# A change to a kernel

A Trainium2 kernel in raw Bass. Each change is traced through the code before it is run; then its result is given, and at the end why.

## The inputs

From the reference program:

~~~python
kernel_name = 'mk_seq_postln_d1_jaxref_r4_9f0d09'
~~~

The reference program's inputs, by name, type and shape:

~~~text
L0_attn_query: float32 [16, 512, 256]
L0_attn_wq: float32 [256, 256]
L0_attn_wk: float32 [256, 256]
L0_attn_wv: float32 [256, 256]
L0_attn_wo: float32 [256, 256]
L0_attn_Aq: float32 [256, 8]
L0_attn_Bq: float32 [8, 256]
L0_attn_Av: float32 [256, 8]
L0_attn_Bv: float32 [8, 256]
L0_ffn_W_exp: float32 [256, 1024]
L0_ffn_b_exp: float32 [1024]
L0_ffn_up_weights: float32 [10, 512, 2, 2]
L0_ffn_up_bias: float32 [1024]
L0_ffn_down_weights: float32 [10, 512, 2, 2]
L0_ffn_W_con: float32 [1024, 256]
L0_ffn_b_con: float32 [256]
L0_ffn_down_bias: float32 [256]
~~~

## The kernel

This version passes the check below. Parts that the changes do not touch are left out, as marked.

~~~python
import concourse.bass as bass
from concourse import mybir
from contextlib import ExitStack
FP32 = mybir.dt.float32
BF16 = mybir.dt.bfloat16
F32R = mybir.dt.float32r
ALU = mybir.AluOpType
ACT = mybir.ActivationFunctionType
AX = mybir.AxisListType
B, T, D = 16, 512, 256
H, DH = 16, 16
HID = 1024
P = 128
NT = T // P
KD = D // P
NHT = HID // P
GH = 4
NG = H // GH
UG = 5
NU = NG * UG
LEAD = 8
R = 8
NPART = 3
PRODUCTS = [(0, 0), (1, 0), (2, 0), (0, 1), (1, 1), (0, 2)]
NK = len(PRODUCTS) * DH
EPS = 1e-5
LORA = 4.0
SCALE = 0.25
STAGES_IN = 7
STAGES_X = 3
NPAIR = HID // 2
DMA = 16
def pos(tile):
    return (tile + NT - 1) % NT
def spread(when, kind, first, per):
    return [(when, first + k, kind, sum(per[:k]), c) for k, c in enumerate(per)]
SETUP_UNITS = (
# ... lines 38 to 40 left out
    [(0, t, "BD", 5 + t, 1) for t in range(9)] +
    [(0, 6, "EL", 0, 1), (0, 9, "EL", 1, 1)] + spread(0, "UM", 7, [1] * NHT) +
    [(0, 15, "ZL", 0, 1)] + spread(0, "XU", 15, [2, 2, 2, 3, 3]) + [(1, 0, "XB", 0, 1)] + spread(1, "UT", 1, [1] * 4) +
    spread(1, "XD", 0, [2, 2] + [1] * 8) + spread(1, "DM", 12, [2] * 4))
def steps(i, static):
    out = []
    def put(kind, b, n=0, top=B):
        if not static or 0 <= b < top:
            out.append((kind, b, n))
    def setup(when, kind, n=0):
        if static and i == when:
            out.append((kind, 0, n))
    first = {0: ("QK", i + 1, 0), 1: ("QK", i + 1, 1), 2: ("QK", i + 1, 2), 3: ("QK", i + 1, 3),
             4: ("W2", i - 2, 0), 5: ("W2", i - 2, 1), 6: ("W2", i - 2, 2), 8: ("W2", i - 2, 3),
             9: ("V", i + 1, 0), 11: ("WO", i - 1, 0), 12: ("WO", i - 1, 1), 13: ("V", i + 1, 1),
             15: ("XT", i - 1, 1), 16: ("W1", i - 1, 1), 17: ("W1", i - 1, 3),
             18: ("W1", i - 1, 5), 19: ("W1", i - 1, 7)}
    second = {14: ("XT", i - 1, 0), 15: ("W1", i - 1, 0), 16: ("W1", i - 1, 2),
              17: ("W1", i - 1, 4), 18: ("W1", i - 1, 6)}
    third = {3: ("MT", i, 1), 7: ("MT", i, 2), 12: ("MT", i, 3), 18: ("MT", i + 1, 0)}
    for t in range(NU):
        g, u = t // UG, t % UG
        if t == 0:
            put("OE", i - 1, 2)
            put("RAW", i - 1, 2)
        if t == 5:
            put("OE", i - 1, 3)
            put("VC", i)
            put("RAW", i - 1, 3)
            put("SMOC", i - 1, 1)
        if t == 10:
            put("OE", i, 0)
            put("RAW", i, 0)
        if t == 15:
            put("OE", i, 1)
            put("RAW", i, 1)
        if t == 14:
            put("LNB", i - 1, 0)
        put("ST", i, t)
        if t in first:
            put(*first[t])
        if t + LEAD < NU:
            put("S", i, t + LEAD)
        else:
            put("S", i + 1, t + LEAD - NU)
        if t in second:
            put(*second[t])
        if u >= 1:
            if g == 0:
                put("PV", i - 1, 4 * (NG - 1) + u - 1)
            else:
                put("PV", i, 4 * (g - 1) + u - 1)
        if t in third:
            put(*third[t])
            put("MROW", third[t][1], third[t][2])
        if t == 0:
            put("ON", i - 1, 0)
            put("GE", i - 2)
        if t == 8:
            put("RB", i - 1, 1)
        if t % UG == 3:
            put("FILL", *[(i, 3), (i + 1, 0), (i + 1, 1), (i + 1, 2)][g])
        for n in range(2):
            if t == 4 * n + 1:
                put("ROPE", i + 1, n)
                put("PART0", i + 1, n)
            if t == 4 * n + 2:
                put("RES1", i + 1, n)
                put("PART1", i + 1, n)
            if t == 4 * n + 3:
                put("PART2", i + 1, n)
                put("QKW", i + 1, n)
        if t == 7:
            put("RCP", i - 1, 1)
            put("REC", i - 1, 1)
        if t == 9:
            put("ON", i - 1, 1)
            put("LNA", i - 2, 1)
            put("XRES", i - 1)
        if t == 11:
            put("LNB", i - 2, 1)
            put("OUT", i - 2)
        if t == 12:
            put("LNA", i - 1, 0)
        if t == 14:
            put("XTL", i + 2, 0, B + 1)
        if t == 16:
            put("SMOC", i, 0)
        if t == 17:
            put("RCP", i, 0)
            put("REC", i, 0)
            put("XHI", i + 2, 0, B + 1)
        if t == 18:
            put("XLO", i + 2, 0, B + 1)
        if t == 19:
            put("RB", i, 0)
        put("SEL", i, t)
        for when, at, kind, n, count in SETUP_UNITS:
            if t == at:
                for k in range(n, n + count):
                    setup(when, kind, k)
    return out
PER = {"QK": 4, "V": 2, "MT": NG, "WO": 2, "XT": KD, "W1": NHT, "W2": NT, "UM": NHT, "UT": 4, "DM": NHT}
def layer(nc, xT_d, x_d, wqk_d, wv_d, lora_d, wo_d, wexpT_d, upin_d, dnin_d, wx_d, bx_d, wcon_d,
          bout_d, cs_d, ident_d, mask_d, out_d):
    ctx = ExitStack()
    with ctx:
        def sb(name, shape, dt=FP32):
            return ctx.enter_context(nc.sbuf_tensor(name, shape, dt))
        def pb(name, shape, dt=FP32):
            return ctx.enter_context(nc.psum_tensor(name, shape, dt))
        def sem(name):
            return ctx.enter_context(nc.semaphore(name))
        q_st = sb("q_st", [P, H, T], BF16)
        k_st = sb("k_st", [P, H, T], BF16)
        pT = sb("pT", [P, 2, UG, 2 * T])
        xT_hi = sb("xT_hi", [P, KD, T], F32R)
        xT_lo = sb("xT_lo", [P, KD, T], F32R)
        cs = sb("cs", [P, 2, T])
        rope_in = sb("rope_in", [P, 4, T])
        rot = sb("rot", [P, 2, T])
        parts = sb("parts", [P, NPART, 2, T], BF16)
        v_new = sb("v_new", [P, NT, D])
        v_aug = sb("v_aug", [P, NT, H, 2 * DH])
        o_raw = sb("o_raw", [P, T])
        o_c = sb("o_c", [P, 2, T])
        r_b = sb("r_b", [P, 2, T])
        s_m = sb("s_m", [64, 64])
        r_m = sb("r_m", [64, 64])
        x_res = sb("x_res", [P, NT, D])
        x1 = sb("x1", [P, NT, D])
        x1T_hi = sb("x1T_hi", [P, KD, T], F32R)
        x1T_lo = sb("x1T_lo", [P, KD, T], F32R)
        gact = sb("gact", [P, NHT, T])
        y = sb("y", [P, NT, D])
        m_raw = sb("m_raw", [P, NT, GH])
# ... lines 177 to 185 left out
        wo = sb("wo", [P, KD, D])
        w2 = sb("w2", [P, NHT, D])
        bias_out = sb("bias_out", [P, D])
        gbias = sb("gbias", [P, NHT])
        ident = sb("ident", [P, P])
        identb = sb("identb", [P, P], BF16)
# ... lines 192 to 197 left out
        w_x = sb("w_x", [P, 2, STAGES_X, 4, 4])
        b_x = sb("b_x", [P, 2, NHT])
        b_t = sb("b_t", [P, 2, 4])
        b_u = sb("b_u", [P, 2, 4])
        ga = gact[:, :, :].rearrange("p a c -> p (a c)")
        mat = [[ga[:, (2 * k + j) * HID:(2 * k + j + 1) * HID] for j in range(2)]
               for k in range(2)]
# ... lines 205 to 216 left out
        half_up = (y, x_res)
        tile_up = [half_up[t // 4][:, t % 4, :] for t in range(NHT)]
        tile_dn = [ga[:, t * D:(t + 1) * D] for t in range(NHT)]
        xT = r_b
        ps_t = pb("ps_t", [P, 2, 2 * T])
        ps_s = pb("ps_s", [P, 2 * T])
        ps_o = pb("ps_o", [P, T])
        ps_m = pb("ps_m", [P, T])
        ps_mb = ps_m[:, :].bitcast(BF16)
        qk_scr = nc.dram_tensor("qk_scr", (B, 2, NPART * DH, H, T), BF16, kind="Internal").ap()
        o_scr = nc.dram_tensor("o_scr", (B, NG, P, T), FP32, kind="Internal").ap()
        m_scr = nc.dram_tensor("m_scr", (B, NG, NPART * GH, T), BF16, kind="Internal").ap()
        r_scr = nc.dram_tensor("r_scr", (B, 2, 8, T), FP32, kind="Internal").ap()
        xT_in = sem("xT_in")
        xres_in = sem("xres_in")
        st_done, exp_done, mask_done = sem("st_done"), sem("exp_done"), sem("mask_done")
        s_done, max_done, msplit = sem("s_done"), sem("max_done"), sem("msplit")
        pv_done, o_evac, raw_out = sem("pv_done"), sem("o_evac"), sem("raw_out")
        sm_in, oc_in, rcp_done, rec_out = sem("sm_in"), sem("oc_in"), sem("rcp_done"), sem("rec_out")
        rb_in, on_done = sem("rb_in"), sem("on_done")
        xh_done, xl_done, x1h_done = sem("xT_hi_done"), sem("xT_lo_done"), sem("x1T_hi_done")
        mrow_out, mrow_in = sem("mrow_out"), sem("mrow_in")
        done = {k: sem(f"{k}_done") for k in PER}
        evac = {k: sem(f"{k}_evac") for k in PER}
        rope_done, p1_done, p2_done = sem("rope_done"), sem("p1_done"), sem("p2_done")
        r1_done, p3_done, qk_out = sem("r1_done"), sem("p3_done"), sem("qk_out")
        fill = [sem(f"fill{g}") for g in range(NG)]
        vcopy = sem("vcopy")
        st6 = [sem("ln1_stats"), sem("ln2_stats")]
        mv2 = [sem("ln1_mv"), sem("ln2_mv")]
        ve1 = [sem("ln1_ve"), sem("ln2_ve")]
        pw1 = [sem("ln1_pow"), sem("ln2_pow")]
        lnd = [sem("ln1_done"), sem("ln2_done")]
        x1b_done, gelu_done, out_sent = sem("x1b_done"), sem("gelu_done"), sem("out_sent")
        c_in, w_in, wx_in, c_ready = sem("c_in"), sem("w_in"), sem("wx_in"), sem("c_ready")
        lo_in, cs_in, wz_in = sem("lora_in"), sem("cos_in"), sem("w_con_in")
        we_in = [sem(f"w_exp{k}_in") for k in range(2)]
        lora_mm, lora_add = sem("lora_mm"), sem("lora_add")
        win_in = [[sem(f"{w}_w{half}_in") for half in range(2)] for w in ("up", "down")]
        bf = [sem("up_stage"), sem("down_stage")]
        bx = [sem("up_cross"), sem("down_cross")]
        bb = sem("bias_stage")
        w_hi, w_lo = sem("w_hi"), sem("w_lo")
        w1h_done = sem("w1_hi_done")
        pool_c = sem("pool_c")
        passed = {nc.sync: sem("sp_passed"), nc.vector: sem("dve_passed"), nc.gpsimd: sem("pool_passed")}
        FILLN = 9 * DMA
        N_WX = 2
        block = ctx.enter_context(nc.Block())
        def each(eng, one):
            for i in (-1, 0, 1, 2):
                for s in steps(i, True):
                    one(s)
            with eng.Fori(3, B - 1) as i:
                for s in steps(i, False):
                    one(s)
            for i in (B - 1, B, B + 1):
                for s in steps(i, True):
                    one(s)
        def wait(eng, s, value):
            if isinstance(value, int) and value <= 0:
                return
            eng.wait_ge(s, value)
        def hold(eng, s, value):
            if isinstance(value, int):
                wait(eng, s, value)
            else:
                eng.wait_ge(s, value)
                eng.sem_inc(passed[eng], 1)
        @block.sync
        def _(sp):
            sp.dma_start(lora, lora_d).then_inc(lo_in, DMA)
            sp.dma_start(xT[:, :, :], xT_d[0, :, :].rearrange("(k p) t -> p k t", p=P))\
              .then_inc(xT_in, DMA)
            sp.dma_start(cs[:, :, :], cs_d).then_inc(cs_in, DMA)
            sp.dma_start(ident[:, :], ident_d).then_inc(c_in, DMA)
            sp.dma_start(mask, mask_d).then_inc(c_in, DMA)
            sp.dma_start(wo[:, :, :], wo_d.rearrange("(k p) c -> p k c", p=P)).then_inc(c_in, DMA)
            sp.dma_start(w_x[:, :, :, :, :], wx_d).then_inc(wx_in, DMA)
            sp.dma_start(b_x[:, :, :], bx_d).then_inc(wx_in, DMA)
            sp.dma_start(b_out, bout_d.partition_broadcast(P)).then_inc(c_in, DMA)
            def one(step):
                kind, b, n = step
# ... lines 300 to 304 left out
                elif kind == "XRES":
                    hold(sp, evac["W2"], NT * b)
                    if isinstance(b, int) and b == 0:
                        sp.wait_ge(done["UT"], 4)
                    sp.dma_start(x_res[:, :, :], x_d[b, :, :].rearrange("(a p) c -> p a c", p=P))\
# ... lines 310 to 315 left out
                elif kind == "ZL":
                    sp.wait_ge(done["UM"], NHT)
                    sp.dma_start(ga[:, 0:NHT * D].rearrange("p (b c) -> p b c", b=NHT),
                                 wcon_d.rearrange("(b p) c -> p b c", p=P)).then_inc(wz_in, DMA)
                elif kind == "QKW":
                    hold(sp, p3_done, 2 * b + n + 1)
                    sp.dma_start(qk_scr[b, n, :, :, :].rearrange("(e i) h t -> (i h) e t", i=8),
                                 parts[:, :, :, :].rearrange("p a e t -> p (a e) t"))\
                      .then_inc(qk_out, DMA)
                elif kind == "FILL":
                    hold(sp, qk_out, 2 * DMA * (b + 1))
                    hold(sp, st_done, NU * (b - 1) + UG * (n + 1))
                    hs = slice(GH * n, GH * n + GH)
                    for first, rows in ((0, 3), (3, 2), (5, 1)):
# ... lines 330 to 335 left out
                elif kind == "MROW":
                    hold(sp, evac["MT"], NG * b + n + 1)
                    sp.dma_start(m_scr[b, n, :, :], m_row[:, :]).then_inc(mrow_out, DMA)
                    hold(sp, mrow_out, DMA * (NG * b + n + 1))
# ... lines 340 to 358 left out
                    hold(sp, rec_out, DMA * (2 * b + n + 1))
                    hold(sp, on_done, 2 * b)
                    if n == 0:
                        hold(sp, xl_done, min(b + 3, B + 1) if isinstance(b, int) else b + 3)
                    sp.dma_start(r_b[:, n, :],
                                 r_scr[b, n, :, :].unsqueeze(1).broadcast_to([8, DH, T]))\
                      .then_inc(rb_in, DMA)
                elif kind == "OUT":
                    hold(sp, lnd[1], b + 1)
                    sp.dma_start(out_d[b, :, :].rearrange("(a p) c -> p a c", p=P), y[:, :, :])\
                      .then_inc(out_sent, DMA)
            each(sp, one)
            sp.wait_ge(out_sent, DMA * B)
        @block.tensor
        def _(pe):
            pe.wait_ge(lo_in, DMA)
            for n in range(2 * KD):
                w, k = n // KD, n % KD
                if n:
                    pe.wait_ge(lora_add, n)
                pe.matmul(ps_m[:, 0:D], lora[:, w, k * P:(k + 1) * P], lora[:, 2 + w, :],
                          start=True, stop=True).then_inc(lora_mm, 1)
            pe.wait_ge(lora_add, 2 * KD)
            pe.wait_ge(w_lo, 2)
            def mm3(out, w, x):
                n = len(w[0])
                for j, (a, c) in enumerate(((0, 0), (0, 1), (1, 0))):
                    for k in range(n):
                        mm = pe.matmul(out, w[a][k], x[c][k], start=(j == 0 and k == 0),
                                       stop=(j == 2 and k == n - 1))
                return mm
            last = [None]
            def one(step):
                kind, b, n = step
                if kind in PER:
                    if last[0]:
                        k0, b0, n0 = last[0]
                        wait(pe, evac[k0], PER[k0] * b0 + n0 + 1)
                    last[0] = step
                if kind == "QK":
                    pe.wait_ge(xl_done, b + 1)
                    mm = mm3(ps_m[:, :],
                             [[w[:, k, n * P:(n + 1) * P] for k in range(KD)] for w in (wqk_hi, wqk_lo)],
                             [[x[:, k, :] for k in range(KD)] for x in (xT_hi, xT_lo)])
                    mm.then_inc(done["QK"], 1)
                elif kind == "V":
                    for j in range(2):
                        ts = slice((2 * n + j) * P, (2 * n + j + 1) * P)
                        mm = mm3(ps_m[:, j * D:(j + 1) * D],
                                 [[x[:, k, ts] for k in range(KD)] for x in (xT_hi, xT_lo)],
                                 [[w[:, k, :] for k in range(KD)] for w in (wv_hi, wv_lo)])
                    mm.then_inc(done["V"], 1)
                elif kind == "S":
                    g, u = n // UG, n % UG
                    if u == 0:
                        pe.wait_ge(fill[g], FILLN * (b + 1))
                    wait(pe, max_done, NU * b + n)
                    def s_mm(off, qt, k0, k1, start):
                        h = hd
                        return pe.matmul(ps_s[:, off:off + (k1 - k0)],
                                         q_st[0:NK, h, pos(qt) * P:(pos(qt) + 1) * P],
                                         k_st[0:NK, h, k0:k1], start=start, stop=False,
                                         skip_group_check=True)
                    def s_mask(o, cols):
                        m = maskb[:, 0:P] if cols == P else \
                            maskb[:, :].rearrange("p (a c) -> p a c", a=2)
                        return pe.matmul(o, identb[:, :], m, start=False, stop=True,
                                         skip_group_check=True)
                    def pairs(bank):
                        return ps_s[:, bank * T:(bank + 1) * T].rearrange("p (a c) -> p a c", a=2)
                    if u < GH:
                        hd = GH * g + u
                        s_mm(0, 3, 0, T, True)
                        s_mask(ps_s[:, 2 * P:3 * P], P)
                        s_mm(T, 2, 0, 2 * P, True)
                        s_mm(T + 2 * P, 2, 3 * P, T, False)
                        s_mm(T + 3 * P, 0, 3 * P, T, False)
# ... lines 436 to 444 left out
                elif kind == "ST":
                    g, u = n // UG, n % UG
                    if u == 0:
                        pe.wait_ge(mrow_in, DMA * (NG * b + g + 1))
                    wait(pe, exp_done, NU * b + n - 1)
                    dst = ps_t[:, n % 2, :]
                    def t_mm(off, h, kt, q0, q1, start):
                        return pe.matmul(dst[:, off:off + (q1 - q0)],
                                         k_st[0:NK + NPART, h, pos(kt) * P:(pos(kt) + 1) * P],
                                         q_st[0:NK + NPART, h, q0:q1], start=start, stop=True,
                                         skip_group_check=True)
# ... lines 456 to 471 left out
                elif kind == "PV":
                    g, c = n // 4, n % 4
                    if c == 0:
                        pe.wait_ge(vcopy, b + 1)
                        wait(pe, o_evac, NG * b + g)
                        pe.wait_ge(mask_done, NU * b + UG * g + GH)
                    if c == 3:
                        pe.wait_ge(mask_done, NU * b + UG * g + UG)
                    kt, q0, q1, off = [(0, 0, T, 0), (1, 0, 3 * P, T + P), (3, 2 * P, 3 * P, T),
                                       (2, P, 3 * P, None)][c]
                    for j in range(GH):
                        src = pT[:, g % 2, j, off:off + q1 - q0] if off is not None else \
                            pT[:, g % 2, GH, 2 * P * j:2 * P * (j + 1)]
                        mm = pe.matmul(ps_o[32 * j:32 * j + 32, q0:q1],
# ... lines 486 to 489 left out
                elif kind == "WO":
                    pe.wait_ge(on_done, 2 * b + 2)
                    for j in range(2):
                        t = 2 * n + j
                        for k in range(KD):
                            mm = pe.matmul(ps_m[:, j * D:(j + 1) * D], o_c[:, k, t * P:(t + 1) * P],
                                           wo[:, k, :], start=(k == 0), stop=(k == KD - 1))
                    mm.then_inc(done["WO"], 1)
                elif kind == "XT":
                    pe.wait_ge(lnd[0], b + 1)
                    for t in range(NT):
                        mm = pe.transpose(ps_m[:, t * P:(t + 1) * P], x1[:, t, n * P:(n + 1) * P],
                                          ident[:, :])
                    mm.then_inc(done["XT"], 1)
                elif kind == "W1":
                    if n == 0:
                        pe.wait_ge(evac["XT"], 2 * b + 2)
                    mm = mm3(ps_m[:, :],
                             [[w[:, k, n * P:(n + 1) * P] for k in range(KD)] for w in (w1_hi, w1_lo)],
                             [[x[:, k, :] for k in range(KD)] for x in (x1T_hi, x1T_lo)])
                    mm.then_inc(done["W1"], 1)
                elif kind == "W2":
                    if n == 0:
                        pe.wait_ge(gelu_done, b + 1)
                    for k in range(NHT):
                        mm = pe.matmul(ps_m[:, 0:D], gact[:, k, n * P:(n + 1) * P], w2[:, k, :],
                                       start=(k == 0), stop=(k == NHT - 1))
                    mm.then_inc(done["W2"], 1)
                elif kind == "UM":
# ... lines 519 to 523 left out
                    m_up = mat[0][STAGES_IN % 2][:, n * P:(n + 1) * P]
                    pe.matmul(ps_m[:, 0:D], m_up, tile_up[n], start=True, stop=True)
                    pe.matmul(ps_m[:, D:D + 1], m_up, b_x[:, 0, n:n + 1], start=False, stop=True,
                              skip_group_check=True).then_inc(done["UM"], 1)
                elif kind == "UT":
# ... lines 529 to 531 left out
                    for t in range(4):
                        mm = pe.transpose(ps_m[:, t * P:(t + 1) * P],
                                          tile_up[4 * half + t][:, k * P:(k + 1) * P], ident[:, :])
                    mm.then_inc(done["UT"], 1)
                elif kind == "DM":
                    if n == 0:
                        pe.wait_ge(bf[1], 6 * STAGES_IN + 1)
                        pe.wait_ge(bx[1], 12 * 4)
                    pe.matmul(ps_m[:, 0:D], mat[1][STAGES_IN % 2][:, n * P:(n + 1) * P], tile_dn[n],
                              start=True, stop=True).then_inc(done["DM"], 1)
            for i in (-1, 0, 1, 2):
                for s in steps(i, True):
                    one(s)
            with pe.Fori(3, B - 1) as i:
                last[0] = ("W1", i - 2, NHT - 1)
                for s in steps(i, False):
                    one(s)
            last[0] = ("W1", B - 3, NHT - 1)
            for i in (B - 1, B, B + 1):
                for s in steps(i, True):
                    one(s)
        @block.scalar
        def _(act):
# ... lines 555 to 566 left out
            def one(step):
                kind, b, n = step
                if kind == "ST":
                    g, u = n // UG, n % UG
                    act.wait_ge(st_done, NU * b + n + 1)
                    if u == 0:
                        wait(act, pv_done, NG * b + g - 1)
                    act.activation(pT[:, g % 2, u, :], ps_t[:, n % 2, :], ACT.Exp, scale=SCALE)\
                       .then_inc(exp_done, 1)
                elif kind == "OE":
                    act.wait_ge(pv_done, NG * b + n + 1)
                    wait(act, raw_out, DMA * (NG * b + n))
                    act.activation(o_raw[:, :], ps_o[:, :], ACT.Copy).then_inc(o_evac, 1)
                elif kind == "V":
                    act.wait_ge(done["V"], 2 * b + n + 1)
                    wait(act, vcopy, b)
                    act.activation(v_new[:, 2 * n:2 * n + 2, :].rearrange("p a c -> p (a c)"),
                                   ps_m[:, :], ACT.Copy).then_inc(evac["V"], 1)
                elif kind == "VC":
                    wait(act, pv_done, NG * b)
                    act.wait_ge(evac["V"], 2 * b + 2)
                    act.wait_ge(pool_c, 1)
                    act.activation(v_aug[:, :, :, 0:DH],
                                   v_new[:, :, :].rearrange("p a (h d) -> p a h d", h=H), ACT.Copy)\
                       .then_inc(vcopy, 1)
                elif kind == "MT":
                    act.wait_ge(done["MT"], NG * b + n + 1)
                    wait(act, mrow_out, DMA * (NG * b + n))
                    act.activation(m_row[:, :], ps_mb[0:NPART * GH, 0:T], ACT.Copy)\
                       .then_inc(evac["MT"], 1)
                elif kind == "PART0":
                    act.wait_ge(rope_done, 2 * b + n + 1)
                    wait(act, qk_out, DMA * (2 * b + n))
                    act.activation(parts[:, 0, :, :], rot[:, :, :], ACT.Copy).then_inc(p1_done, 1)
                elif kind == "PART1":
                    act.wait_ge(r1_done, 2 * b + n + 1)
                    act.activation(parts[:, 1, :, :], rot[:, :, :], ACT.Copy).then_inc(p2_done, 1)
                elif kind == "XT":
                    act.wait_ge(done["XT"], 2 * b + n + 1)
                    wait(act, done["W1"], NHT * b)
                    act.activation(x1T_hi[:, n, :], ps_m[:, :], ACT.Copy).then_inc(x1h_done, 1)
                elif kind == "UT":
                    k, half = n // 2, n % 2
                    act.wait_ge(done["UT"], n + 1)
                    act.activation(w1_hi[:, k, T * half:T * (half + 1)], ps_m[:, :], ACT.Copy)\
                       .then_inc(w1h_done, 1)
                elif kind == "XHI":
                    act.wait_ge(xT_in, DMA * (b + 1))
                    act.wait_ge(done["QK"], 4 * b)
                    act.wait_ge(done["V"], 2 * b)
                    act.activation(xT_hi[:, :, :], xT[:, :, :], ACT.Copy).then_inc(xh_done, 1)
                elif kind == "W1" and n % 2 == 0:
                    act.wait_ge(done["W1"], NHT * b + n + 1)
                    act.activation(gact[:, n, :], ps_m[:, :], ACT.Identity, bias=gbias[:, n:n + 1])\
                       .then_inc(evac["W1"], 1)
                elif kind == "GE":
                    act.wait_ge(evac["W1"], NHT * (b + 1))
                    act.activation(gact[:, :, :], gact[:, :, :], ACT.Gelu).then_inc(gelu_done, 1)
                elif kind == "BU" and n + 2 < 2 * STAGES_IN:
                    act.wait_ge(bf[0], 3 * n + 3)
                    act.dma_start(win[0][n % 2],
                                  upin_d[n // 2 + 1, HID * (n % 2):HID * (n % 2 + 1)]
                                  .partition_broadcast(P)).then_inc(win_in[0][n % 2], DMA)
            each(act, one)
        @block.vector
        def _(dve):
            dve.memset(k_st[96:P, :, :], 1.0).then_inc(c_ready, 1)
            dve.wait_ge(w_in, 2 * DMA)
            for n in range(2 * KD):
                dst = (wqk, wv)[n // KD][:, n % KD, 0:D]
                dve.wait_ge(lora_mm, n + 1)
                dve.scalar_tensor_tensor(out=dst, in0=ps_m[:, 0:D], scalar=LORA, in1=dst,
                                         op0=ALU.mult, op1=ALU.add).then_inc(lora_add, 1)
            dve.wait_ge(xh_done, 1)
            dve.tensor_tensor(xT_lo[:, :, :], xT[:, :, :], xT_hi[:, :, :].bitcast(FP32), ALU.subtract)\
               .then_inc(xl_done, 1)
            for n, (lo, w, hi) in enumerate(((wqk_lo, wqk, wqk_hi), (wv_lo, wv, wv_hi))):
                dve.wait_ge(w_hi, n + 1)
                dve.tensor_tensor(lo[:, :, :], w, hi[:, :, :].bitcast(FP32), ALU.subtract).then_inc(w_lo, 1)
            dve.wait_ge(c_in, DMA * 4)
            dve.tensor_tensor(bias_out[:, :], b_out[:, 1, :], b_out[:, 0, :], ALU.add).then_inc(c_ready, 1)
            dve.tensor_copy(identb[:, :], ident[:, :]).then_inc(c_ready, 1)
            dve.tensor_copy(maskb[:, :], mask).then_inc(c_ready, 1)
            dve.tensor_copy(mat[0][0].rearrange("p (b c) -> p b c", b=NHT),
                            ident[:, :].unsqueeze(1).broadcast_to([P, NHT, P])).then_inc(bf[0], 1)
            dve.wait_ge(cs_in, DMA)
            def one(step):
                kind, b, n = step
                if kind == "S":
                    g, u = n // UG, n % UG
                    dve.wait_ge(s_done, NU * b + n + 1)
                    if u < GH:
                        for off, cols, qt in ((0, T, 3), (T, 3 * P, 2), (T + 3 * P, P, 0)):
                            ins = dve.tensor_reduce(m_raw[:, pos(qt), u:u + 1], ps_s[:, off:off + cols],
                                                    AX.X, ALU.max, negate=True)
                        ins.then_inc(max_done, 1)
                    else:
# ... lines 664 to 667 left out
                        dve.wait_ge(max_done, NU * b + n + 1)
                        wait(dve, done["MT"], NG * b + g)
                        dve.tensor_copy(m_part[:, :, 0, :], m_raw[:, :, :]).then_inc(msplit, 1)
                        dve.wait_ge(msplit, c0 + 1)
# ... lines 672 to 678 left out
                elif kind == "QK":
                    dve.wait_ge(done["QK"], 4 * b + n + 1)
                    if n % 2 == 0:
                        wait(dve, rope_done, 2 * b + n // 2)
                    a, c = ((0, 0), (1, 1)) if n % 2 == 0 else ((2, 1), (3, 0))
                    dve.tensor_tensor(rope_in[:, a[0], :], ps_m[:, :], cs[:, a[1], :], ALU.mult)
                    dve.tensor_tensor(rope_in[:, c[0], :], ps_m[:, :], cs[:, c[1], :], ALU.mult)\
                       .then_inc(evac["QK"], 1)
                elif kind == "RES1":
                    dve.wait_ge(p1_done, 2 * b + n + 1)
                    dve.tensor_tensor(rot[:, :, :], rot[:, :, :], parts[:, 0, :, :], ALU.subtract)\
                       .then_inc(r1_done, 1)
                elif kind == "PART2":
                    dve.wait_ge(p2_done, 2 * b + n + 1)
                    dve.tensor_tensor(parts[:, 2, :, :], rot[:, :, :], parts[:, 1, :, :],
                                      ALU.subtract).then_inc(p3_done, 1)
                elif kind == "XLO":
                    dve.wait_ge(xh_done, b + 1)
                    dve.tensor_tensor(xT_lo[:, :, :], xT[:, :, :], xT_hi[:, :, :].bitcast(FP32), ALU.subtract)\
                       .then_inc(xl_done, 1)
                elif kind == "XT":
                    dve.wait_ge(x1h_done, 2 * b + n + 1)
                    dve.tensor_tensor(x1T_lo[:, n, :], ps_m[:, :], x1T_hi[:, n, :].bitcast(FP32),
                                      ALU.subtract).then_inc(evac["XT"], 1)
                elif kind == "RCP":
                    dve.wait_ge(sm_in, DMA * (2 * b + n + 1))
                    wait(dve, rec_out, DMA * (2 * b + n))
                    dve.reciprocal(r_m[:, :], s_m[:, :]).then_inc(rcp_done, 1)
                elif kind == "WO":
                    dve.wait_ge(done["WO"], 2 * b + n + 1)
                    if n == 0:
                        dve.wait_ge(xres_in, DMA * (b + 1))
                        if isinstance(b, int) and b == 0:
                            dve.wait_ge(bx[1], 12 * 4)
                        wait(dve, x1b_done, b)
                        wait(dve, done["XT"], 2 * b)
                    dve.tensor_tensor(x1[:, 2 * n:2 * n + 2, :].rearrange("p a c -> p (a c)"),
                                      ps_m[:, :],
                                      x_res[:, 2 * n:2 * n + 2, :].rearrange("p a c -> p (a c)"),
                                      ALU.add).then_inc(evac["WO"], 1)
                elif kind == "W1" and n % 2:
                    dve.wait_ge(done["W1"], NHT * b + n + 1)
                    dve.tensor_scalar(gact[:, n, :], ps_m[:, :], gbias[:, n:n + 1], None, ALU.add)\
                       .then_inc(evac["W1"], 1)
                elif kind == "W2":
                    dve.wait_ge(done["W2"], NT * b + n + 1)
                    if n == 0:
                        dve.wait_ge(x1b_done, b + 1)
                        wait(dve, out_sent, DMA * b)
                    dve.tensor_tensor(y[:, n, :], ps_m[:, 0:D], x_res[:, n, :], ALU.add)\
                       .then_inc(evac["W2"], 1)
                elif kind == "LNA":
                    src = (x1, y)[n]
                    dve.wait_ge((evac["WO"], evac["W2"])[n], (2, NT)[n] * (b + 1))
                    for t in range(NT):
                        ins = dve.bn_stats(stats[:, n, t, :], src[:, t, :])
                    ins.then_inc(st6[n], 1)
                    hold(dve, st6[n], b + 1)
                    for t in range(NT):
                        ins = dve.bn_aggr(mv[:, n, t, :], stats[:, n, t, :])
                    ins.then_inc(mv2[n], 1)
                    dve.wait_ge(mv2[n], b + 1)
                    dve.tensor_scalar(ve[:, n, :], mv[:, n, :, 1], EPS, None, ALU.add)\
                       .then_inc(ve1[n], 1)
                elif kind == "LNB":
                    src = (x1, y)[n]
                    dve.wait_ge(pw1[n], b + 1)
                    for t in range(NT):
                        ins = dve.tensor_scalar(src[:, t, :], src[:, t, :], mv[:, n, t, 0:1],
                                                rstd[:, n, t:t + 1], ALU.subtract, ALU.mult)
                    ins.then_inc(lnd[n], 1)
                elif kind == "BU":
                    butterfly_in(dve, 0, n, mat[0], win[0], win_in[0], bf[0], tmp_v)
                elif kind == "UM":
                    dve.wait_ge(done["UM"], n + 1)
                    dve.tensor_copy(b_x[:, 0, n:n + 1], ps_m[:, D:D + 1]).then_inc(bb, 1)
                    dve.tensor_copy(tile_up[n], ps_m[:, 0:D]).then_inc(evac["UM"], 1)
                elif kind == "UT":
                    k, half = n // 2, n % 2
                    cols = slice(T * half, T * (half + 1))
                    dve.wait_ge(w1h_done, n + 1)
                    dve.tensor_tensor(w1_lo[:, k, cols], ps_m[:, :], w1_hi[:, k, cols].bitcast(FP32),
                                      ALU.subtract).then_inc(evac["UT"], 1)
                elif kind == "DM":
                    dve.wait_ge(done["DM"], n + 1)
                    dve.tensor_copy(w2[:, n, :], ps_m[:, 0:D]).then_inc(evac["DM"], 1)
                elif kind in ("XU", "XD"):
                    k = int(kind == "XD")
                    if k and n == 0:
                        dve.wait_ge(wz_in, DMA)
                    elif n == 0:
                        dve.wait_ge(evac["UM"], NHT)
                    stage = n // 4 if k == 0 else STAGES_X - 1 - n // 4
                    cross(dve, (tile_up, tile_dn)[k], w_x[:, k, :, :, :], stage, n % 4, tmp_x, bx[k], 4 * n)
                elif kind == "XB":
                    dve.wait_ge(bb, NHT)
                    c = NHT
                    for st in range(STAGES_X):
                        pairs = b_x[:, 0, :].rearrange("p (n x k) -> p n x k", x=2, k=2 ** st)
# ... lines 778 to 785 left out
                        for half in range(2):
                            dve.tensor_tensor(pairs[:, :, half, :],
                                              b_t[:, half, :].rearrange("p (n k) -> p n k", k=2 ** st),
                                              b_u[:, half, :].rearrange("p (n k) -> p n k", k=2 ** st),
                                              ALU.add).then_inc(bb, 1)
                            c += 1
                        dve.wait_ge(bb, c)
                    dve.tensor_tensor(gbias[:, :], b_x[:, 1, :], b_x[:, 0, :], ALU.add).then_inc(c_ready, 1)
                    dve.wait_ge(c_ready, 5)
            each(dve, one)
        @block.gpsimd
        def _(pool):
# ... lines 798 to 803 left out
            pool.wait_ge(c_in, DMA * 4)
            pool.tensor_copy(mat[1][0].rearrange("p (b c) -> p b c", b=NHT),
                             ident[:, :].unsqueeze(1).broadcast_to([P, NHT, P])).then_inc(bf[1], 1)
            def one(step):
                kind, b, n = step
                if kind == "SEL":
                    g, u = n // UG, n % UG
                    hold(pool, exp_done, NU * b + n + 1)
                    if u < GH:
# ... lines 813 to 818 left out
                elif kind == "ROPE":
                    pool.wait_ge(evac["QK"], 4 * b + 2 * n + 2)
                    wait(pool, p3_done, 2 * b + n)
                    pool.tensor_tensor(rot[:, 0, :], rope_in[:, 0, :], rope_in[:, 2, :], ALU.subtract)
                    pool.tensor_tensor(rot[:, 1, :], rope_in[:, 1, :], rope_in[:, 3, :], ALU.add)\
                        .then_inc(rope_done, 1)
                elif kind == "ON":
                    pool.wait_ge(rb_in, DMA * (2 * b + n + 1))
                    pool.wait_ge(oc_in, DMA * (2 * b + n + 1))
                    pool.tensor_tensor(o_c[:, n, :], o_c[:, n, :], r_b[:, n, :], ALU.mult)\
                        .then_inc(on_done, 1)
                elif kind == "LNA":
                    pool.wait_ge(ve1[n], b + 1)
                    pool.tensor_tensor(rstd[:, n, :], ve[:, n, :], mhalf[:, :], ALU.pow)\
                        .then_inc(pw1[n], 1)
                elif kind == "LNB" and n == 0:
                    pool.wait_ge(lnd[0], b + 1)
                    pool.wait_ge(c_ready, 4)
                    pool.tensor_tensor(x_res[:, :, :], x1[:, :, :],
                                       bias_out[:, :].unsqueeze(1).broadcast_to([P, NT, D]), ALU.add)\
                        .then_inc(x1b_done, 1)
                elif kind == "BD":
# ... lines 841 to 846 left out
def butterfly_in(eng, which, m, mat, w, w_in, count, tmp):
# ... lines 848 to 860 left out
    eng.tensor_tensor(dst[:, :, half, :], t[:, 0, :].rearrange("p (n k) -> p n k", k=size),
                      t[:, 1, :].rearrange("p (n k) -> p n k", k=size), ALU.add).then_inc(count, 1)
def cross(eng, tiles, w, st, p, tmp, count, n):
    size = 2 ** st
    a = (p // size) * 2 * size + p % size
    first, second = tiles[a], tiles[a + size]
    if n:
        eng.wait_ge(count, n)
    eng.tensor_scalar(tmp[:, 0, :], second, w[:, st, 1, p:p + 1], None, ALU.mult).then_inc(count, 1)
    eng.tensor_scalar(tmp[:, 1, :], first, w[:, st, 2, p:p + 1], None, ALU.mult).then_inc(count, 1)
    eng.wait_ge(count, n + 2)
    eng.scalar_tensor_tensor(out=first, in0=first, scalar=w[:, st, 0, p:p + 1], in1=tmp[:, 0, :],
                             op0=ALU.mult, op1=ALU.add).then_inc(count, 1)
    eng.scalar_tensor_tensor(out=second, in0=second, scalar=w[:, st, 3, p:p + 1], in1=tmp[:, 1, :],
                             op0=ALU.mult, op1=ALU.add).then_inc(count, 1)
def kernel(**inputs):
    import numpy as np
    import concourse.bacc as bacc
    from concourse.bass_utils import run_bass_kernel_spmd as run
    def inp(name):
        return np.asarray(inputs["L0_" + name])
# ... lines 882 to 890 left out
    def stage_weights(w, turned):
        w = w.reshape(w.shape[0], NPAIR, 4).transpose(0, 2, 1)
        return w[:, [0, 2, 1, 3]] if turned else w
    up, down = stage_weights(inp("ffn_up_weights"), False), stage_weights(inp("ffn_down_weights"), True)
    def across(w):
        return w[STAGES_IN:].reshape(STAGES_X, 4, 4, P).transpose(3, 0, 1, 2)
    i = np.arange(0, DH, 2, dtype=np.float32) / DH
    theta = order.astype(np.float32)[:, None] / np.float32(10000.0) ** i[None, :]
    theta = np.repeat(theta.T.astype(np.float64), H, axis=0)
    tri = np.where(np.arange(P)[None, :] > np.arange(P)[:, None], np.float32(-1e30), np.float32(0))
    arrays = {
        "xT": xT,
# ... lines 903 to 910 left out
        "wx": np.stack([across(up), across(down)], axis=1),
        "bx": np.stack([inp("ffn_b_exp").reshape(NHT, P).T, inp("ffn_up_bias").reshape(NHT, P).T], axis=1),
        "wcon": inp("ffn_W_con"),
        "bout": np.stack([inp("ffn_b_con"), inp("ffn_down_bias")]),
# ... lines 915 to 920 left out
    for name in arrays:
        arrays[name] = np.ascontiguousarray(arrays[name])
        a = arrays[name]
        args.append(nc.dram_tensor(f"in_{name}", a.shape, mybir.dt.from_np(a.dtype), kind="ExternalInput").ap())
    args.append(nc.dram_tensor("out_0", (B, T, D), FP32, kind="ExternalOutput").ap())
# ... lines 926 to 930 left out
~~~

## The check

Each version is built for the chip and then run in the instruction-level simulator with its race detector on. The run must end, and the outputs must be finite and agree with the reference within bounds. A version can fail by a data race, a semaphore race, a deadlock, NaN or inf, wrong values, a read of memory that it has not written, or a refusal by the build. The simulator fills memory that was never written with NaN and refuses most reads of bytes that still belong to an earlier tile.

## Change 1, to the kernel above

~~~diff
--- before.py
+++ after.py
@@ -94,27 +94,29 @@
             put(*third[t])
             put("MROW", third[t][1], third[t][2])
         if t == 0:
-            put("ON", i - 1, 0)
             put("GE", i - 2)
-        if t == 8:
+        if t == 7:
             put("RB", i - 1, 1)
-        if t % UG == 3:
-            put("FILL", *[(i, 3), (i + 1, 0), (i + 1, 1), (i + 1, 2)][g])
         for n in range(2):
             if t == 4 * n + 1:
                 put("ROPE", i + 1, n)
+            if t == 4 * n + 2:
                 put("PART0", i + 1, n)
-            if t == 4 * n + 2:
+            if t == 3 * n + 3:
                 put("RES1", i + 1, n)
+            if t == 4 * n + 3:
                 put("PART1", i + 1, n)
-            if t == 4 * n + 3:
+            if t == 4 * n + 4:
                 put("PART2", i + 1, n)
                 put("QKW", i + 1, n)
-        if t == 7:
+        if t % UG == 3:
+            put("FILL", *[(i, 3), (i + 1, 0), (i + 1, 1), (i + 1, 2)][g])
+        if t == 6:
             put("RCP", i - 1, 1)
             put("REC", i - 1, 1)
+        if t == 8:
+            put("ON", i - 1, 1)
         if t == 9:
-            put("ON", i - 1, 1)
             put("LNA", i - 2, 1)
             put("XRES", i - 1)
         if t == 11:
@@ -135,6 +137,8 @@
         if t == 19:
             put("RB", i, 0)
         put("SEL", i, t)
+        if t == 2:
+            put("ON", i - 1, 0)
         for when, at, kind, n, count in SETUP_UNITS:
             if t == at:
                 for k in range(n, n + count):
@@ -258,6 +262,7 @@
         bb = sem("bias_stage")
         w_hi, w_lo = sem("w_hi"), sem("w_lo")
         w1h_done = sem("w1_hi_done")
+        w1_act = sem("W1_evac_act")
         pool_c = sem("pool_c")
         passed = {nc.sync: sem("sp_passed"), nc.vector: sem("dve_passed"), nc.gpsimd: sem("pool_passed")}
         FILLN = 9 * DMA
@@ -394,6 +399,8 @@
                     if last[0]:
                         k0, b0, n0 = last[0]
                         wait(pe, evac[k0], PER[k0] * b0 + n0 + 1)
+                        if k0 == "W1":
+                            wait(pe, w1_act, NHT * b0 + n0 + 1)
                     last[0] = step
                 if kind == "QK":
                     pe.wait_ge(xl_done, b + 1)
@@ -615,12 +622,13 @@
                     act.wait_ge(done["QK"], 4 * b)
                     act.wait_ge(done["V"], 2 * b)
                     act.activation(xT_hi[:, :, :], xT[:, :, :], ACT.Copy).then_inc(xh_done, 1)
-                elif kind == "W1" and n % 2 == 0:
+                elif kind == "W1":
                     act.wait_ge(done["W1"], NHT * b + n + 1)
-                    act.activation(gact[:, n, :], ps_m[:, :], ACT.Identity, bias=gbias[:, n:n + 1])\
-                       .then_inc(evac["W1"], 1)
+                    act.activation(gact[:, n, 0:D], ps_m[:, 0:D], ACT.Identity, bias=gbias[:, n:n + 1])\
+                       .then_inc(w1_act, 1)
                 elif kind == "GE":
                     act.wait_ge(evac["W1"], NHT * (b + 1))
+                    act.wait_ge(w1_act, NHT * (b + 1))
                     act.activation(gact[:, :, :], gact[:, :, :], ACT.Gelu).then_inc(gelu_done, 1)
                 elif kind == "BU" and n + 2 < 2 * STAGES_IN:
                     act.wait_ge(bf[0], 3 * n + 3)
@@ -716,9 +724,9 @@
                                       ps_m[:, :],
                                       x_res[:, 2 * n:2 * n + 2, :].rearrange("p a c -> p (a c)"),
                                       ALU.add).then_inc(evac["WO"], 1)
-                elif kind == "W1" and n % 2:
+                elif kind == "W1":
                     dve.wait_ge(done["W1"], NHT * b + n + 1)
-                    dve.tensor_scalar(gact[:, n, :], ps_m[:, :], gbias[:, n:n + 1], None, ALU.add)\
+                    dve.tensor_scalar(gact[:, n, D:T], ps_m[:, D:T], gbias[:, n:n + 1], None, ALU.add)\
                        .then_inc(evac["W1"], 1)
                 elif kind == "W2":
                     dve.wait_ge(done["W2"], NT * b + n + 1)
~~~

### Trace

1. Hunks in diff order.
- `steps`: `ON(i-1,0)` moves from t=0 to t=2, after `SEL`. `RB(i-1,1)` goes 8 to 7, `RCP`/`REC(i-1,1)` 7 to 6, and `ON(i-1,1)` 9 to 8. `FILL` moves behind the rope loop. `PART0` goes to t=4n+2, `RES1` to 3n+3, `PART1` to 4n+3, `PART2`/`QKW` to 4n+4. Buffers: `r_b`, `o_c`, `rot`, `parts`, `qk_scr`, `s_m`, `r_m`.
- A new semaphore `w1_act`.
- PE: a second wait, on `w1_act`, when the previous `ps_m` user was W1.
- ACT W1: every n, columns 0:D of `ps_m` into `gact`. `GE` gains a wait on `w1_act`.
- DVE W1: every n, columns D:T of `ps_m` into `gact`, incrementing `evac["W1"]`.

2. Rope chain, DVE and ACT. The times are ROPE at 1, 5; PART0 at 2, 6; RES1 at 3, 6; PART1 at 3, 7; PART2 and QKW at 4, 8. Does the odd `3 * n + 3` cause a cycle? At t=6, DVE runs W2, S(i,14), then `RES1(i+1,1)`, which waits `p1_done >= 2b+2`. ACT gives that in PART0 at t=6 after ST(i,6). PART0 needs `rope_done >= 2b+2` (ROPE at t=5) and `qk_out >= DMA*(2b+1)` (QKW n=0 at t=4). ROPE at t=5 needs `p3_done >= 2b+1`, from PART2 at t=4, earlier on DVE. Every producer stands earlier on its own queue, so no cycle appears. The data waits are unchanged.

3. SP order. Does `FILL(i+1,0)` at t=8 now stand before the QKW it needs? It holds `qk_out >= 2*DMA*(b+1)`, so QKW n=1 must be issued first. QKW n=1 is put at t=4+4=8 inside the loop, and the `FILL` line now follows that loop: correct order. At t=3, `FILL(i,3)` needs of the QKWs only batch i's, of the previous iteration. S(i+1,0) comes at t=12 and has its four-step margin.

4. The normalising chain. SMOC(i-1,1) is at t=5, RCP and REC at t=6, RB at t=7, ON at t=8. RCP waits `sm_in >= DMA*(2b+2)`; SMOC is ahead on SP. REC follows RCP, RB holds `rec_out`, and ON waits `rb_in` and `oc_in`. `ON(i-1,0)` at t=2 needs RB(i-1,0) from t=19 of the iteration before. RB n=1 holds `on_done >= 2b`, from the batch before. WO at t=11 waits `on_done >= 2b+2`, and both ONs precede it on Pool. On Pool, SEL(i,2) before ON needs only `exp_done`, which does not depend on ON. The XTL load into `r_b` stays at t=14, after both ONs; its body is left out, but the relative order is kept. This chain closes.

5. W1 semaphore counts. Batch 0, n=0: PE increments `done["W1"]` to 1; ACT raises `w1_act` to 1 and DVE raises `evac["W1"]` to 1. PE before W1 n=1 waits 1 and 1. At the end of batch 0 both are 8, and `GE` waits 8 on each. At dynamic entry i=3, `last[0] = ("W1", i - 2, NHT - 1)` gives 8*1+8=16; batches 0 and 1 have produced 16 each. The final reset, b0=B-3=13, gives 112, equal to 14 batches of 8. Each semaphore has a single incrementing engine. Counts agree.

6. Bytes of `gact`. ACT writes `[n, 0:256]`, DVE `[n, 256:512]`, so no SBUF overlap. Do the new parts overwrite setup data? In i=1, W1(0,0) at t=15 writes `ga[:,0:512]`, which is `tile_dn[0]` and `tile_dn[1]`; DM 0 and 1 ran at t=12, and `done["W1"]` comes later on PE. DM 6 and 7 at t=15 read `tile_dn[6]` and `[7]`, which lie in gact 3, and `mat[1][1]`, which lies in gact 6 and 7. W1 1 starts at t=16. Both halves wait on PE. W2 reads of the previous batch are likewise earlier on PE. `gbias` on DVE is written by DVE before its own `c_ready` wait of 5; ACT already read the tensor for even n, and lnd[0], XT and W1 chain from DVE after XB.

7. Operands. The shapes are [P,256] on each side; a PSUM source and a [P,1] bias pointer are legal on both engines. No new SBUF or PSUM space is taken.

8. The PSUM bank of W1. `ps_m` is [P,512] FP32, 2 KiB: one bank. Do two engines touch it at once? ACT: `act.wait_ge(done["W1"], NHT * b + n + 1)` then reads `ps_m[:, 0:D]`. DVE: `dve.wait_ge(done["W1"], NHT * b + n + 1)` then reads `ps_m[:, D:T]`. Both are released by the same increment, and neither waits on `w1_act` or `evac["W1"]` of the other. Both cover all 128 partitions, hence all four quadrants of the bank. The Trainium skill's PSUM page states that ScalarE-read with VectorE-read on one bank and quadrant raises `PSUM_COLLISION`, with disjoint columns as well, and that readers then mostly get wrong data. Nothing in the change orders the pair.

9. Was such a pair in the kernel before? Formerly even n belonged to ACT and odd n to DVE, with PE waiting `evac["W1"]` between them. The XT pair is serial: DVE waits `x1h_done`, which ACT's read raises. UT is serial through `w1h_done`. QK, V, WO and W2 have one reader each. So the printed `ps_m` evacuations keep two engines apart, and the W1 split is the first exception. PE itself is held by both semaphores before its next write, so the write side stays safe.

10. First occurrence: i=1, t=15, W1(0,0), then eight times per batch. ACT and DVE may come to it at different moments because each has other work, but no semaphore prevents the overlap; a detector that works from ordering would see it on any schedule.

11. Weighing. The schedule moves build no cycle, and the counts and `gact` regions hold. The one unordered pair is the ACT and DVE reading of the single bank of `ps_m` in W1, a bank conflict. What stays open is whether two reads are reported; the bank rule names reads against reads. The forecast is a bank-conflict race at the first W1 evacuation, ahead of any wrong value.

Verdict before the run: it fails with a data race (chance of passing: 30 in 100).

### Result

The version failed with a data race.

~~~text
PsumBankConflict: PSUM bank conflict (core 0): Activation READ(ps_m) and the earlier DVE READ(ps_m) both use PSUM bank 7, partitions 0-31, and nothing orders them: the earlier instruction is DVE instruction #401 and engine Activation is only synchronized with DVE instructions through #397.
Prior Instruction I-5148 : DVE TensorScalarPtr wait:S[W1_done]>=1 out=[dt.float32@gact_set+256:[[4096, 128], [1, 256]]] in=[dt.float32@ps_m_set+256:[[512, 128], [1, 256]], dt.float32@gbias_set:[[8, 128], [1, 1]]] op0=AluOpType.add reverse0=False op1=AluOpType.bypass reverse1=False apply_transpose=False is_tensor_scalar_addr=False is_scalar_tensor_tensor=False is_tensor_tensor_scan=False negate_second_output=False  update:S[W1_evac]++1
Current Instruction I-3961 : ACT Activation wait:S[W1_done]>=1 out=[dt.float32@gact_set:[[4096, 128], [1, 256]]] in=[dt.float32@ps_m_set:[[512, 128], [1, 256]], dt.float32@gbias_set:[[8, 128], [1, 1]], 1, 0] func=ActivationFunctionType.Identity  update:S[W1_evac_act]++1
~~~

## Trying a fix

Step 8 found this: `done["W1"]` at 1 releases both readers of `ps_m`, bank 7 in the message, and Activation is synchronized with DVE only through #397, not #401. A repair that keeps both engines reading this one bank and quadrant must order the two half reads; a DVE wait on `w1_act` keeps the split.

~~~diff
--- before.py
+++ after.py
@@ -727,4 +727,5 @@
                 elif kind == "W1":
                     dve.wait_ge(done["W1"], NHT * b + n + 1)
+                    dve.wait_ge(w1_act, NHT * b + n + 1)
                     dve.tensor_scalar(gact[:, n, D:T], ps_m[:, D:T], gbias[:, n:n + 1], None, ALU.add)\
                        .then_inc(evac["W1"], 1)
~~~

ACT's read of columns 0:D now completes before DVE reads D:T, and PE still waits for both before its next write. The count NHT * b + n + 1 matches one ACT increment per W1 tile. ACT reaches each W1 without waiting for DVE's read of the same tile, so no new cycle appears. The next `w1_act` increment follows on the same engine. The remaining risk is a fault of the moved steps in a left-out line, such as SMOC or XTL. Chance of passing: 85 in 100.

The patched version passed the check.

The run confirms that one wait, `dve.wait_ge(w1_act, NHT * b + n + 1)`, orders the pair in the simulator; the patched version was not run on a chip. It cures the fault and keeps the split, giving up only the overlap of the two half reads, which the bank rule forbids. An ACT wait on `evac["W1"]` before its own read would be another place to mend. The moved steps passed along with it.

## Why change 1 failed

The deciding rule is in the message and in the Trainium skill's PSUM page: two engines on one bank and quadrant collide, ScalarE-read with VectorE-read included, at disjoint columns too. Before the change even n went to ACT and odd n to DVE, whole width, with PE waiting `evac["W1"]` between tiles. By that page a chip raises `PSUM_COLLISION` and mostly returns wrong data when the reads overlap.

The trace in hindsight. The forecast was right, and step 8 decided it. One sentence of step 5 is false, without effect on the verdict: in batch 0, `DM` 6 and 7 stand on PE between W1 n=0 and W1 n=1 (the setup units come last in t=15 of i=1), so `DM` 6 makes the waits of 1 and 1, and W1 n=1 waits for `evac["DM"]`. The W1 totals of 8, 16 and 112 and the gact regions of step 6 hold. The result settles the doubt left in step 11: the checker does report reads against reads. It also confirms step 10's first place, since both instructions wait for `W1_done` >= 1. Step 4 rested partly on left-out bodies (`SMOC`, `REC`, `XTL`); the patched version keeps those moves and passes in the simulator.

To carry over. When a change splits one PSUM tile's evacuation between ScalarE and VectorE, check whether the halves lie in one bank and quadrant and whether one read waits for the other; disjoint columns do not separate them.
